# A change to a kernel

A Trainium2 kernel in raw Bass. Each change is traced through the code before it is run; then its result is given, and at the end why.

## The inputs

From the reference program:

~~~python
kernel_name = 'mk_gnn_ffn_d1_gnn_r8_d37eb0'
~~~

The reference program's inputs, by name, type and shape:

~~~text
x: float32 [6250, 256]
src: int32 [100000]
dst: int32 [100000]
L0_gnn_W1: float32 [512, 256]
L0_gnn_g1: float32 [512]
L0_gnn_b1: float32 [512]
L0_gnn_W2: float32 [256, 512]
L0_gnn_g2: float32 [256]
L0_gnn_b2: float32 [256]
L0_ffn_W1: float32 [256, 1024]
L0_ffn_b1: float32 [1024]
L0_ffn_Wg: float32 [1024, 8]
L0_ffn_bg: float32 [8]
L0_ffn_Wd: float32 [8, 1024, 256]
L0_ffn_bd: float32 [8, 256]
~~~

## The kernel

This version passes the check below. Parts that the changes do not touch are left out, as marked.

~~~python
from contextlib import ExitStack
import concourse.bass as bass
from concourse import mybir
F32, F16, I32, F32R = mybir.dt.float32, mybir.dt.float16, mybir.dt.int32, mybir.dt.float32r
ACT = mybir.ActivationFunctionType
ALU = mybir.AluOpType
AX = mybir.AxisListType
P = 128
N, C, IC, HID, NEXP, NE = 6250, 256, 512, 1024, 8, 100000
EPS = 1e-5
NT = -(-N // P)
NP_ = NT * P
LAST = N - (NT - 1) * P
KC, KI, KH = C // P, IC // P, HID // P
WIN = 5
NW = N // WIN
SB = 250
# ... lines 18 to 21 left out
WP, WJ = 125, 10
KEYS = WIN * NT
RING = 5
NTE = -(-NE // P)
# ... lines 26 to 30 left out
T1SCALE = 2048.0
def gnn_ffn_kernel(nc, x, src, dst, w1t, g1, b1, w2t, g2, b2, fw1, fb1, fwg, fbg, fwd, fbd, out, upto=99):
    with ExitStack() as ctx:
        m = Names()
        m.sem = lambda name: ctx.enter_context(nc.semaphore(name))
        base = 16512
        def at(name, off, shape, dt):
            return nc.alloc_sbuf_tensor_at(name, shape, dt, offset=base + off)
        R1, R2, R3, R4, R5 = 0, 52224, 102400, 152576, 177664
        END = 229368 - base
        m.at = at
        m.r1, m.r2, m.r3, m.r4, m.r5 = R1, R2, R3, R4, R5
        m.x = at("x_sb", R3, [P, NT, C], F32)
        m.table1 = at("table1", R1, [P, NT, 2 * C], F16)
        m.table2 = at("table2", R2, [P, NT, 2 * C], F16)
        m.agg1 = at("agg1", R2, [P, KC, NP_], F32)
# ... lines 47 to 49 left out
        m.rows = at("rows", R1, [P, NT, RW], F32)
        m.disB = at("disB", R4, [P, NP_], F32)
# ... lines 52 to 54 left out
        take = Place(m, R5)
# ... lines 56 to 60 left out
        m.id16 = small("id16", [P], F16)
# ... lines 62 to 64 left out
        m.disP = small("disP", [NT], F32)
        m.mean = small("mean", [NT], F32)
        m.rstd = small("rstd", [NT], F32)
# ... lines 68 to 80 left out
        m.beta = small("beta", [KH], F32)
# ... lines 82 to 87 left out
        m.work = take.next
        m.ps = ctx.enter_context(nc.psum_tensor("ps", [P, 8, 512], F32))
# ... lines 90 to 96 left out
        m.s_chain, m.chained = m.sem("chain"), 0
# ... lines 98 to 100 left out
        args.fw1, args.fb1, args.fwg, args.fbg, args.fwd, args.fbd = fw1, fb1, fwg, fbg, fwd, fbd
        m.s_align = [m.sem(f"align_{n}") for n in ("dve", "rowi", "edges", "keyw", "keyt", "spare")]
# ... lines 103 to 105 left out
        m.agg = aggregate_tensors(m)
        aggregate(nc, m, 0, m.table1, m.agg1, T1SCALE)
        if upto < 3: return m
        linear1(nc, m, args)
        if upto < 4: return m
# ... lines 111 to 116 stand in the diff
        return m
class Names:
    pass
class Place:
    def __init__(self, m, start):
        self.m, self.next = m, start
    def __call__(self, name, shape, dt):
        size = mybir.dt.size(dt)
        for n in shape[1:]:
            size *= n
        t = self.m.at(name, self.next, shape, dt)
# ... lines 128 to 134 stand in the diff
        else:
# ... lines 136 to 141 stand in the diff
        srcv = t.edges[:, :, 0:P]
        eng.tensor_tensor(t.dl[:, :, :], dstv, m.w5[:WP, :].unsqueeze(2).to_broadcast([WP, WJ, P]), ALU.subtract).then_inc(t.s_dve, 1)
        eng.tensor_scalar(t.chunk[:, :, :], srcv, 7, None, ALU.arith_shift_right).then_inc(t.s_dve, 1)
        eng.tensor_scalar(t.lowi[:, :, :], srcv, P - 1, None, ALU.bitwise_and).then_inc(t.s_dve, 1)
        eng.wait_ge(t.s_dve, runs * 6 + 4)
        eng.scalar_tensor_tensor(t.keyw[:, :, :], t.dl[:, :, :], float(NT), t.chunk[:, :, :], ALU.mult, ALU.add).then_inc(t.s_keyw, 1)
        eng.tensor_copy(t.lowf[:, :, :], t.lowi[:, :, :]).then_inc(t.s_keyw, 1)
        for b in range(5):
            eng.wait_ge(t.s_keyt, runs * 5 + b + 1)
# ... lines 151 to 156 left out
        eng.wait_ge(t.s_dve, runs * 6 + 6)
    elif name == "gpsimd":
        eng.wait_ge(t.s_rowi, runs + 1)
# ... lines 160 to 163 left out
    elif name == "tensor":
        eng.wait_ge(t.s_keyw, runs * 2 + 2)
        for k in range(2 * WJ):
            b, q = divmod(k, 4)
            from_ = (t.keyw if k < WJ else t.lowf)[:, k % WJ, :]
            ins = eng.transpose(m.ps[:, b, q * WP:(q + 1) * WP], from_, m.id32[:WP, :WP])
            if q == 3:
                ins.then_inc(t.s_keyt, 1)
def align_tensors(m, tag, off):
# ... lines 173 to 175 left out
    t.dl = m.at(f"dl_{tag}", off + 10240, [WP, WJ, P], F32)
    t.chunk = m.at(f"chunk_{tag}", off + 15360, [WP, WJ, P], I32)
    t.lowi = m.at(f"lowi_{tag}", off + 20480, [WP, WJ, P], I32)
    t.keyw = m.at(f"keyw_{tag}", off + 25600, [WP, WJ, P], F32)
    t.lowf = m.at(f"lowf_{tag}", off + 30720, [WP, WJ, P], F32)
    t.rowf = m.at(f"rowf_{tag}", off + 35840, [WP, WJ], F32)
    t.spare = m.at(f"spare_{tag}", off + 35968, [WP, WJ], F32)
    t.rowi = m.at(f"rowi_{tag}", off + 35904, [WP, WJ], I32)
    return t
# ... lines 185 to 190 stand in the diff
    head_i = m.at("head_i", off, [1, NTE], I32)
# ... lines 192 to 197 stand in the diff
    padt = take("padt", [1, 2, EPAD - NE], I32)
    far_f = take("far_f", [1, P], F32)
    nodes, tcnt, rowf = take("nodes", [P, NT], F32), take("tcnt", [P, NT], F32), take("nrowf", [P, NT], F32)
    rowi = take("nrowi", [P, NT], I32)
# ... lines 202 to 208 stand in the diff
    wn, wm = take("win_n", [WP, WJ], F32), take("win_m", [WP, 1], F32)
    lv, lvi = take("lv", [1, 4], F32), take("lvi", [1, 4], I32)
    st, mv, vare = take("ln_st", [P, NT, 6], F32), take("ln_mv", [P, NT, 2], F32), take("vare", [P, NT], F32)
    t = align_tensors(m, "pa", m.r2 + 12544)
    S = m.sem
    s_x, s_heads, s_pads, s_pad_mem, s_copy, s_rows = S("a_x"), S("a_heads"), S("a_pads"), S("a_pad_mem"), S("a_copy"), S("a_rows")
# ... lines 215 to 220 stand in the diff
        def _(sp):
            with nc.allow_non_contiguous_dma("the first dst of each edge tile"):
                sp.dma_start(head_i[0:1, :], bass.AP(a.dst.tensor, 0, [[P, 1], [P, NTE]])).then_inc(s_heads, 16)
# ... lines 224 to 239 left out
            with nc.allow_non_contiguous_dma("batch norm's parameters to partitions"):
                sp.dma_start(m.bn_g1[:, :], a.g1.rearrange("(f p) -> p f", p=P)).then_inc(s_par, 16)
                sp.dma_start(m.bn_b1[:, :], a.b1.rearrange("(f p) -> p f", p=P)).then_inc(s_par, 16)
                sp.dma_start(m.bn_g2[:, :], a.g2.rearrange("(f p) -> p f", p=P)).then_inc(s_par, 16)
                sp.dma_start(m.bn_b2[:, :], a.b2.rearrange("(f p) -> p f", p=P)).then_inc(s_par, 16)
# ... lines 245 to 254 left out
            sp.dma_start(m.disB[:, :], bass.AP(m.dis_dram.tensor, 0, [[0, P], [1, NP_]])).then_inc(s_disB, 16)
            sp.wait_ge(s_par, 64)
# ... lines 257 to 262 stand in the diff
            pool.iota(nodes[:, :], [[P, NT]], base=0, channel_multiplier=1, allow_small_or_imprecise_dtypes=True).then_inc(s_const, 1)
            pool.memset(m.id32[:, :], 0.0).then_inc(s_const, 1)
            pool.memset(m.id16[:, :], 0.0).then_inc(s_const, 1)
            pool.memset(mhalfT[:, :], -0.5).then_inc(s_const, 1)
            pool.wait_ge(s_const, 4)
            for mat in (m.id32, m.id16):
                pool.affine_select(out=mat[:, :], in_=mat[:, :], compare_op=ALU.not_equal, fill=1.0,
                                   base=0, pattern=[[-1, P]], channel_multiplier=1).then_inc(s_const, 1)
            pool.iota(m.iota_r[:, :], [[1, P]], base=0, channel_multiplier=0, allow_small_or_imprecise_dtypes=True).then_inc(s_const, 1)
            pool.iota(m.iota_k[:, :], [[1, KEYS + 1]], base=0, channel_multiplier=0, allow_small_or_imprecise_dtypes=True).then_inc(s_const, 1)
            pool.iota(m.w5[:WP, :], [[WIN, WJ]], base=0, channel_multiplier=WIN * WJ, allow_small_or_imprecise_dtypes=True).then_inc(s_const, 1)
            pool.wait_ge(s_copy, 32)
            pool.wait_ge(s_pads, 48)
            for i in range(NT):
                if i % NG == 0:
                    pool.wait_ge(s_nrow, i // NG + 1)
# ... lines 279 to 287 left out
        def _(pe):
            pe.wait_ge(s_headf, 2)
            for k in range(2):
                pe.matmul(m.ps[:, k, 0:NHALF], m.ones[0:1, :], head_f[0:1, k * NHALF:(k + 1) * NHALF],
                          start=True, stop=True).then_inc(s_headp, 1)
            pe.wait_ge(s_const, 6)
            pe.wait_ge(s_first, 1)
            pe.transpose(m.ps[:NT, 2, 0:P], first[:, :], m.id32[:, :]).then_inc(s_firstT, 1)
            pe.wait_ge(s_deg, 1)
            pe.transpose(m.ps[:, 4, 0:NT], degT[:, :], m.id32[:NT, :NT]).then_inc(s_degP, 1)
            pe.wait_ge(s_wm, 1)
            pe.transpose(m.ps[:1, 3, 0:WP], wm[:, :], m.id32[:WP, :WP]).then_inc(s_wmT, 1)
            pe.wait_ge(s_dis, 1)
            pe.transpose(m.ps[:NT, 5, 0:P], m.disP[:, :], m.id32[:, :]).then_inc(s_disT, 1)
            scales[2](pe)
            align_edges(m, t, pe, "tensor", 0, True)
        @block.vector
        def _(dve):
# ... lines 306 to 314 left out
            dve.wait_ge(s_heads, 16)
            dve.tensor_copy(head_f[:, :], head_i[:, :]).then_inc(s_headf, 1)
# ... lines 317 to 333 stand in the diff
            link(last)
            for i in range(NT):
                last = dve.bn_aggr(mv[:, i, :], st[:, i, :])
            link(last)
            dve.tensor_copy(m.mean[:, :], mv[:, :, 0])
            dve.tensor_scalar(vare[:, :], mv[:, :, 1], EPS, None, ALU.add).then_inc(s_vare, 1)
            dve.wait_ge(s_near, 16 * NT)
            link(dve.tensor_tensor(less[:, :, :], near[:, :, :], nodes[:, :].unsqueeze(2).to_broadcast([P, NT, P]), ALU.is_lt))
            link(dve.tensor_reduce(cnt[:, :], less[:, :, :], AX.X, ALU.add))
            dve.scalar_tensor_tensor(first[:, :], rowf[:, :], float(P), cnt[:, :], ALU.mult, ALU.add).then_inc(s_first, 1)
# ... lines 344 to 347 left out
            dve.tensor_scalar(degT[:, :], degT[:, :], 1.0, None, ALU.add).then_inc(s_deg, 1)
            dve.wait_ge(s_degP, 1)
            dve.tensor_copy(degP[:, :], m.ps[:, 4, 0:NT]).then_inc(s_degP, 1)
# ... lines 351 to 353 left out
            link(dve.scalar_tensor_tensor(wn[:, :], m.row0[:WP, :], float(-ROW), wb[:, 0::WIN], ALU.mult, ALU.add))
# ... lines 355 to 357 left out
            link(dve.tensor_scalar(lv[:, 1:2], lv[:, 0:1], float(P - 1), float(P), ALU.add, ALU.max))
            link(dve.tensor_copy(lvi[:, 0:1], lv[:, 1:2]))
# ... lines 360 to 423 stand in the diff
    g.oh_r, g.oh_k = take("oh_r", [P, RING, GRP, P], F16), take("oh_k", [P, RING, GRP, KEYS + 1], F16)
    g.col_k, g.col_r = take("col_k", [P, 2, WPS], F32), take("col_r", [P, 2, WPS], F32)
    g.part = take("agg_part", [P, KC, SB], F32)
    g.align = align_tensors(m, "agg", m.r3)
    g.s_col = m.sem("agg_col")
    g.s_oh = m.sem("agg_oh")
    g.s_used = m.sem("agg_used")
    g.s_adj = m.sem("agg_adj")
    g.s_half = m.sem("agg_half")
    g.s_part = m.sem("agg_part")
    g.s_evac = m.sem("agg_evac")
    g.s_go = m.sem("agg_go")
    g.s_step = m.sem("agg_step")
    return g
def aggregate(nc, m, second, table, agg, factor):
    a = m.agg
    oh_r, oh_k, col_k, col_r, t = a.oh_r, a.oh_k, a.col_k, a.col_r, a.align
    s_col, s_oh, s_used, s_adj, s_half, s_evac = a.s_col, a.s_oh, a.s_used, a.s_adj, a.s_half, a.s_evac
# ... lines 442 to 478 left out
    def add_half(dve, b, s, h, part):
        cols = bass.ds(s * SB, SB)
# ... lines 481 to 553 left out
    with nc.Block() as block:
        @block.vector
        def _(dve):
            chain_on(m, dve)(dve.memset(m.step16[:, :], 0.0))
            if not second:
                dve.sem_inc(s_evac, KC)
            walk(dve, "vector", v_head, v_step, v_tail)
        @block.tensor
        def _(pe):
            if not second:
                pe.sem_inc(s_used, RING)
                pe.sem_inc(s_half, KC)
            walk(pe, "tensor", t_head, t_step, t_tail)
        @block.scalar
        def _(act):
            if not second:
                act.sem_inc(s_adj, RING)
            walk(act, "scalar", a_head, a_step, a_tail)
        @block.gpsimd
        def _(pool):
            nlev = pool.value_load(m.levels[0:1, 0:1], min_val=1, max_val=NTE + 1)
            with pool.Fori(0, nlev) as level:
                run = pool.snap(level + nlev) if second else level
                with pool.If(nlev > 1):
                    between_levels(pool, "gpsimd", run)
# ... lines 579 to 585 left out
def linear1(nc, m, a):
    take = Place(m, m.work)
# ... lines 588 to 590 left out
    S = m.sem
# ... lines 592 to 596 left out
    cols = lambda s: bass.ds(s * SB, SB)
    with nc.Block() as block:
        @block.sync
        def _(sp):
            sp.dma_start(raw[:, :, :], a.w1t.rearrange("(k p) f -> p k f", p=P)).then_inc(s_raw, 16)
# ... lines 602 to 610 left out
        def _(dve):
# ... lines 612 to 631 left out
        def _(act):
            act.sem_inc(s_h, 4)
            f32r_halves(None, act, raw[:, :, :], w_hi[:, :, :], w_lo[:, :, :], s_raw, 16, s_whi, 1, s_wlo)
            def high(s, par):
                act.wait_ge(s_mm, 2 * s + 2)
                act.activation(u_hi[:, par, :, :], m.agg1[:, :, cols(s)], ACT.Copy).then_inc(s_uhi, 1)
            def evacuate(s, par):
                for q in range(2):
                    act.wait_ge(s_mm, 2 * s + (q + 1 + 4))
                    act.activation(h_of[q][:, :, cols(s)], m.ps[:, 4 * par + 2 * q:4 * par + 2 * q + 2, 0:SB], ACT.Copy).then_inc(s_h, 1)
            def step(s, par, n):
                if n is None or n + 1 < NSB:
                    high(s + 1, 1 - par)
                if n is None or n >= 1:
                    evacuate(s - 1, 1 - par)
            high(0, 0)
            walk(act, step)
            evacuate(NSB - 1, 0)
        @block.tensor
        def _(pe):
            pe.sem_inc(s_mm, 4)
            pe.wait_ge(s_wlo, 1)
            def step(s, par, n):
                pe.wait_ge(s_ulo, s + 1)
                for q in range(2):
                    pe.wait_ge(s_h, 2 * s + (q + 1))
                    for f in (2 * q, 2 * q + 1):
                        for n, (w, u) in enumerate(((w_hi, u_hi), (w_lo, u_hi), (w_hi, u_lo))):
                            for k in range(KC):
                                last = pe.matmul(m.ps[:, 4 * par + f, 0:SB], w[:, k, f * P:(f + 1) * P], u[:, par, k, :],
                                                 start=n == 0 and k == 0, stop=n == 2 and k == KC - 1)
                    last.then_inc(s_mm, 1)
            walk(pe, step)
def chain_on(m, dve):
    def link(ins):
        m.chained += 1
        ins.then_inc(m.s_chain, 1)
        dve.wait_ge(m.s_chain, m.chained)
    return link
def norm1(nc, m, a):
    take = Place(m, m.work)
# ... lines 673 to 675 left out
    take = Place(m, m.r3 - 2048)
# ... lines 677 to 680 left out
    S = m.sem
    s_raw, s_whi, s_wlo, s_ve, s_mh, s_rs = S("e_raw"), S("e_whi"), S("e_wlo"), S("e_ve"), S("e_mh"), S("e_rs")
    s_b, s_bp, s_top, s_topT, s_sc, s_scB = S("e_b"), S("e_bp"), S("e_top"), S("e_topT"), S("e_sc"), S("e_scB")
    with nc.Block() as block:
        @block.sync
        def _(sp):
            sp.dma_start(raw[:, :, :], a.w2t.rearrange("(k p) c -> p k c", p=P)).then_inc(s_raw, 16)
        @block.scalar
        def _(act):
            f32r_halves(None, act, raw[:, :, :], m.w2_hi[:, :, :], m.w2_lo[:, :, :], s_raw, 16, s_whi, 1, s_wlo)
        @block.gpsimd
        def _(pool):
            pool.memset(mh[:, :], -0.5).then_inc(s_mh, 1)
            pool.wait_ge(s_mh, 1)
            pool.wait_ge(s_ve, 1)
            pool.tensor_tensor(rs[:, :], ve[:, :], mh[:, :], ALU.pow).then_inc(s_rs, 1)
        @block.tensor
        def _(pe):
            pe.wait_ge(s_b, 1)
            for c in range(KC):
                for k in range(KI):
                    last = pe.matmul(m.ps[:, 0, c:c + 1], wabs[:, k, c * P:(c + 1) * P], bnd[:, k:k + 1],
                                     start=k == 0, stop=k == KI - 1)
            last.then_inc(s_bp, 1)
            pe.wait_ge(s_top, 1)
            pe.transpose(m.ps[:1, 1, 0:P], top[:, :], m.id32[:, :]).then_inc(s_topT, 1)
            pe.wait_ge(s_sc, 1)
            pe.matmul(m.ps[:, 2, 0:1], m.ones[0:1, :], one[0:1, 3:4], start=True, stop=True).then_inc(s_scB, 1)
        @block.vector
        def _(dve):
# ... lines 711 to 735 left out
def linear2(nc, m, a):
    norm1(nc, m, a)
    take = Place(m, m.work2)
    h_hi, h_lo = take("h_hi", [P, 2, KI, P], F32R), take("h_lo", [P, 2, KI, P], F32R)
    S = m.sem
# ... lines 741 to 756 left out
    with nc.Block() as block:
        @block.vector
        def _(dve):
            dve.sem_inc(s_tlo, 4)
            def split(i, par, pair):
                cols = bass.ds(i * P, P)
# ... lines 763 to 786 left out
        def _(act):
# ... lines 788 to 792 left out
            def high(i, bank):
                act.wait_ge(s_mm, i + (1 + 2))
                act.activation(m.table2[:, bass.ds(i, 1), :C].rearrange("p a c -> p (a c)"), m.ps[:, bank, 0:C], ACT.Copy,
                               scale=m.disP[:, bass.ds(i, 1)]).then_inc(s_thi, 1)
# ... lines 797 to 805 left out
        def _(pe):
            pe.sem_inc(s_mm, 2)
            def step(pe, i, q, pair, n):
                pe.wait_ge(s_split, i + 1)
                pe.wait_ge(s_tlo, i + 1)
                for k, (h, w) in enumerate(((h_hi, m.w2_hi), (h_hi, m.w2_lo), (h_lo, m.w2_hi))):
                    for f in range(KI):
                        last = pe.matmul(m.ps[:, q, 0:C], h[:, q % 2, f, :], w[:, f, :],
                                         start=k == 0 and f == 0, stop=k == 2 and f == KI - 1)
                last.then_inc(s_mm, 1)
            walk(step)(pe)
    self_loops(nc, m, "l2", m.table2, m.agg2, 1.0)
def finish_gnn(nc, m, a):
    x = m.x
    x1 = m.at("x1_sb", m.r2, [P, NT, C], F32)
    take = Place(m, m.work)
    mv2 = take("mv2", [P, KC, 2], F32)
# ... lines 823 to 828 stand in the diff
    ve3, rs3, shift3 = take("ve3", [P, NT], F32), take("rs3", [P, NT], F32), take("shift3", [P, NT], F32)
    S = m.sem
    s_x, s_xt, s_ve, s_mh, s_rs, s_aff, s_v, s_tr, s_sum = (S("g_" + n) for n in ("x", "xt", "ve", "mh", "rs", "aff", "v", "tr", "sum"))
    s_shift, s_xn, s_h, s_x1, s_ve3, s_rs3, s_shift3, s_out = (S("g_" + n) for n in ("shift", "xn", "h", "x1", "ve3", "rs3", "shift3", "out"))
    pairs = [(2 * g, min(2, NT - 2 * g)) for g in range(-(-NT // 2))]
    eights = [(8 * g, min(8, NT - 8 * g)) for g in range(-(-NT // 8))]
    with nc.Block() as block:
        @block.sync
        def _(sp):
            for i in range(6):
                sp.dma_start(x[:, 8 * i:8 * i + 8, :],
# ... lines 840 to 845 stand in the diff
            sp.wait_ge(s_out, 16 * len(eights))
        @block.gpsimd
        def _(pool):
            pool.memset(mh[:, :], -0.5).then_inc(s_mh, 1)
            pool.wait_ge(s_mh, 1)
            pool.wait_ge(s_ve, 1)
            pool.tensor_tensor(rs2[:, :], ve2[:, :], mh[:, :KC], ALU.pow).then_inc(s_rs, 1)
            for q in range(NT // NG):
                t = slice(q * NG, (q + 1) * NG)
                pool.wait_ge(s_ve3, q + 1)
                pool.tensor_tensor(rs3[:, t], ve3[:, t], mh[:, t], ALU.pow).then_inc(s_rs3, 1)
        @block.vector
        def _(dve):
# ... lines 859 to 870 left out
            def add(g):
                t0, k = pairs[g]
                dve.wait_ge(s_xn, g + 1)
                dve.wait_ge(s_tr, g + 1)
                dve.tensor_tensor(xn[:, g % RX, 0:k, :], xn[:, g % RX, 0:k, :],
                                  m.ps[:, g % 4, 0:k * C].rearrange("p (t c) -> p t c", c=C), ALU.add).then_inc(s_h, 1)
            def residual(g):
                t0, k = pairs[g]
                dve.wait_ge(s_h, g + 1)
                dve.scalar_tensor_tensor(x1[:, t0:t0 + k, :], xn[:, g % RX, 0:k, :], 0.0, x[:, t0:t0 + k, :],
                                         ALU.max, ALU.add).then_inc(s_x1, 1)
            def stats(g):
                t0, k = pairs[g]
                dve.wait_ge(s_x1, g + 1)
                for i in range(t0, t0 + k):
                    dve.bn_stats(st3[:, i, :], x1[:, i, :]).then_inc(s_sum, 1)
                    if (i + 1) % NG == 0:
                        t = slice(i + 1 - NG, i + 1)
                        dve.wait_ge(s_sum, i + 1)
                        for n in range(i + 1 - NG, i + 1):
# ... lines 891 to 897 stand in the diff
                dve.wait_ge(s_rs3, q + 1)
                dve.scalar_tensor_tensor(shift3[:, t], mv3[:, t, 0], -1.0, rs3[:, t], ALU.mult, ALU.mult).then_inc(s_shift3, 1)
            for g in range(len(pairs) + 2):
                if g < len(pairs):
                    add(g)
                if 1 <= g <= len(pairs):
# ... lines 904 to 910 stand in the diff
                act.wait_ge(s_shift3, q + 1)
                for i in range(q * NG, (q + 1) * NG):
                    act.activation(m.rows[:, i, 0:C], x1[:, i, :], ACT.Identity, bias=shift3[:, i:i + 1], scale=rs3[:, i:i + 1])
# ... lines 914 to 916 left out
            for g, (t0, k) in enumerate(pairs):
                if g >= RX:
                    act.wait_ge(s_x1, g + 1 - RX)
                for i in range(k):
                    last = act.activation(xn[:, g % RX, i, :], x[:, t0 + i, :], ACT.Identity,
                                          bias=shift[:, t0 + i:t0 + i + 1], scale=m.rstd[:, t0 + i:t0 + i + 1])
                last.then_inc(s_xn, 1)
                if g == 0:
                    act.wait_ge(s_aff, 1)
                for h in range(KC):
                    v = m.agg2[:, h, t0 * P:(t0 + k) * P]
# ... lines 928 to 934 stand in the diff
            for g, (t0, k) in enumerate(pairs):
                pe.wait_ge(s_v, g + 1)
                if g >= 4:
                    pe.wait_ge(s_x1, g - 3)
                for i in range(k):
                    for h in range(KC):
                        last = pe.transpose(m.ps[:, g % 4, i * C + h * P:i * C + (h + 1) * P],
                                            m.agg2[:, h, (t0 + i) * P:(t0 + i + 1) * P], m.id32[:, :])
                last.then_inc(s_tr, 1)
def ffn_scales(m, a):
    raw = m.at("w1f_abs", m.r1 + NP_ * 4, [P, KC, HID], F32)
    wd_raw = m.at("wd_abs", m.r1 + NP_ * 4 + 8192, [P, 2, NEXP, C], F32)
    take = Place(m, m.r1 + NP_ * 4 + 8192 * 3)
    asum, bsum, babs = take("asum", [P, KH], F32), take("bsum", [P, KH], F32), take("babs", [P, KH], F32)
    rb, inv, prod, low = take("rb", [P, KH], F32), take("inv", [P, KH], F32), take("prod", [P, KH], F32), take("low", [P, 1], F32)
    one = take("one_f", [1, 1], F32)
    wg_abs, gsum = take("wg_abs", [P, KH, NEXP], F32), take("gsum", [P, KH], F32)
    S = m.sem
    s_w1, s_b1, s_wd, s_abs, s_free, s_wabs, s_bp, s_low, s_lowT, s_one, s_G = (
        S("h_" + n) for n in ("w1", "b1", "wd", "abs", "free", "wabs", "bp", "low", "lowT", "one", "G"))
    s_wdp = [S("h_wd0"), S("h_wd1")]
    def on_sync(nc, sp):
        sp.dma_start(raw[:, :, :], a.fw1.rearrange("(k p) h -> p k h", p=P)).then_inc(s_w1, 16)
# ... lines 958 to 971 stand in the diff
            for k in range(KC):
                last = pe.matmul(m.ps[:, 0, h:h + 1], raw[:, k, h * P:(h + 1) * P], m.ones[:, 0:1], start=k == 0, stop=k == KC - 1)
# ... lines 974 to 978 left out
    def on_vector(dve):
        link = chain_on(m, dve)
# ... lines 981 to 986 left out
        dve.wait_ge(s_w1, 16)
# ... lines 988 to 1008 left out
def ffn(nc, m, a):
    take = Place(m, m.r2)
    m.wd_hi, m.wd_lo = take("wd_hi", [P, NEXP, KH, C], F16), take("wd_lo", [P, NEXP, KH, C], F16)
    m.w1_hi, m.w1_lo = take("fw1_hi", [P, KC, HID], F32R), take("fw1_lo", [P, KC, HID], F32R)
    m.xt_hi, m.xt_lo = take("xt_hi", [P, 2, KC, 2 * P], F32R), take("xt_lo", [P, 2, KC, 2 * P], F32R)
    m.hf = take("hf", [P, KH, 2 * P], F32)
    m.h_hi, m.h_lo = take("h16_hi", [P, 2, KH, 2 * P], F16), take("h16_lo", [P, 2, KH, 2 * P], F16)
    m.work3 = take.next
    m.hidden = hidden_semaphores(m, "hid")
# ... lines 1018 to 1023 stand in the diff
    u.first = 0
    u.tr = m.sem(f"{tag}_tr")
    u.xthi = m.sem(f"{tag}_xthi")
    u.xt = m.sem(f"{tag}_xt")
# ... lines 1028 to 1033 stand in the diff
def pe_ahead(pe, u):
    pe.sem_inc(u.up, 2 * KH)
    pe.sem_inc(u.done, 2)
def dve_ahead(dve, u):
    dve.sem_inc(u.xt, 1)
    dve.sem_inc(u.split, KH)
def pe_transpose(pe, m, u, i, rows, ntile):
# ... lines 1041 to 1045 left out
def pe_hidden(pe, m, u, i, par, ntile, between):
# ... lines 1047 to 1049 left out
    for h in range(KH):
        pe.wait_ge(u.gelu, i * KH + (h + 1))
# ... lines 1052 to 1058 left out
def act_xt(act, m, u, i, par, ntile):
    i = i + u.first
    act.wait_ge(u.tr, i + 1)
    act.wait_ge(u.up, i * KH + KH)
    act.activation(m.xt_hi[:, par, :, 0:ntile * P],
                   m.ps[:, TBANK, :].rearrange("p (k n) -> p k n", k=KC)[:, :, 0:ntile * P], ACT.Copy).then_inc(u.xthi, 1)
def act_hidden(act, m, u, i, par, ntile, nxt):
# ... lines 1066 to 1071 stand in the diff
        act.wait_ge(u.up, i * KH + (h + 1 + 2 * KH))
        act.wait_ge(u.split, i * KH + (h + 1))
        act.activation(m.hf[:, h, 0:n], m.ps[:, h % UB, 0:n], ACT.Gelu, bias=m.b1f[:, h:h + 1]).then_inc(u.gelu, 1)
# ... lines 1075 to 1080 left out
    high(KH - 1)
def dve_xt(dve, m, u, i, par, ntile):
    i = i + u.first
    dve.wait_ge(u.xthi, i + 1)
    dve.tensor_tensor(m.xt_lo[:, par, :, 0:ntile * P],
                      m.ps[:, TBANK, :].rearrange("p (k n) -> p k n", k=KC)[:, :, 0:ntile * P],
                      m.xt_hi[:, par, :, 0:ntile * P].bitcast(F32), ALU.subtract).then_inc(u.xt, 1)
# ... lines 1088 to 1095 stand in the diff
            dve_xt(dve, m, u, i + 1 - u.first, 1 - par, nxt)
        if h in between:
            between[h]()
REG = 6400
# ... lines 1100 to 1113 stand in the diff
    now = take("now", [P, 2, NEXP], F32)
    sc, best = take("sc", [P, 2, NEXP], F32), take("best", [P, 2], F32)
    oh, ohf = take("oh", [P, 2, 2, NEXP], F16), take("ohf", [P, 2, 2, NEXP], F32)
    rk, slotf, slot = take("rk", [P, 2, NEXP], F32), take("slotf", [P, 2], F32), take("slot", [P, NT], I32)
# ... lines 1118 to 1120 left out
    stage = take("stage", [P, 2, 2, C], F32)
    tv, tb, nt, nti = take("tv", [1, 64], F32), take("tb", [1, NEXP + 1], F32), take("nt", [1, NEXP], F32), take("nti", [1, NEXP], I32)
# ... lines 1123 to 1133 stand in the diff
    def steps(eng, step):
        for i in range(4):
# ... lines 1136 to 1139 left out
        for i in range(NPAIR - 2, NPAIR + 1):
            step(eng, i, i % 2, i)
# ... lines 1142 to 1151 stand in the diff
            sp.wait_ge(s_prob, 1)
            with nc.allow_non_contiguous_dma("each token's probability behind its row of x1"):
                sp.dma_start(m.x1_dram[:, C:C + 1].rearrange("(t p) c -> p t c", p=P), m.probs[:, :].unsqueeze(2)).then_inc(s_store, 16)
            sp.wait_ge(s_store, 16)
        @block.gpsimd
        def _(pool):
            pool.iota(rows[:, :, RW - 1].bitcast(I32), [[P, NT]], base=0, channel_multiplier=1).then_inc(s_const, 1)
# ... lines 1159 to 1162 left out
            pool.affine_select(out=tri[:, :], in_=tri[:, :], compare_op=ALU.is_ge, fill=0.0,
                               base=-1, pattern=[[1, P]], channel_multiplier=-1).then_inc(s_const, 1)
            pool.affine_select(out=valid[:, :], in_=valid[:, :], compare_op=ALU.is_ge, fill=0.0,
                               base=LAST - 1, pattern=[[0, 1]], channel_multiplier=-1).then_inc(s_const, 1)
            pool.iota(prow[:, RW - 1:RW].bitcast(I32), [[0, 1]], base=N, channel_multiplier=0).then_inc(s_const, 1)
            pool.iota(prio[:, :], [[-1, NEXP]], base=NEXP, channel_multiplier=0, allow_small_or_imprecise_dtypes=True).then_inc(s_const, 1)
# ... lines 1169 to 1193 left out
        def _(pe):
# ... lines 1195 to 1236 left out
        def _(act):
            act.sem_inc(u.gelu, UB)
            act.wait_ge(s_w1, 16)
            act.activation(m.w1_hi[:, :, :], w1_raw[:, :, :], ACT.Copy).then_inc(s_w1hi, 1)
            act.wait_ge(s_par, 48)
            act.activation(wg[:, :, 0:NEXP], wg_raw[:, :, :], ACT.Copy).then_inc(s_w1hi, 1)
            act_xt(act, m, u, 0, 0, 2)
            def step(act, i, par, n):
                nxt = 0 if n == NPAIR else 1 if n == NPAIR - 1 else 2
                act_hidden(act, m, u, i, par, 1 if n == NPAIR else 2, nxt)
                if n is not None and n < 4:
                    for k in (2 * n, 2 * n + 1):
                        act.wait_ge(s_wd[k % 2], 16 * (k // 2 + 1))
                        act.activation(m.wd_hi[:, :, k, :], wd_raw[k % 2][:, :, :], ACT.Copy, scale=m.alpha[:, k:k + 1]).then_inc(s_wdhi, 1)
            steps(act, step)
            act.wait_ge(s_oh, NPAIR + 1)
            act.activation(lg[:, 0:NT, :], lg[:, 0:NT, :], ACT.Exp).then_inc(s_ex, 1)
        @block.vector
        def _(dve):
# ... lines 1256 to 1343 left out
def experts(nc, m, a):
    RB4 = 4
    take = Place(m, m.r1)
# ... lines 1347 to 1353 left out
    S = m.sem
# ... lines 1355 to 1360 left out
    with nc.Block() as block:
        @block.sync
        def _(sp):
            def load(i, q):
                for j in range(2):
                    at = sp.value_load(m.tile_row[0:1, bass.ds(2 * i + j, 1)], min_val=0, max_val=NEXP * REG)
                    sp.dma_start(r[:, q, j, :], m.sorted_rows[bass.ds(at, P), :]).then_inc(s_row[q], 16)
            for i in range(RB4):
                load(i, i)
            sp.dma_start(bd[:, :, :].rearrange("p e c -> p (e c)"), bass.AP(a.fbd.tensor, 0, [[0, P], [1, NEXP * C]])).then_inc(s_bd, 16)
            with sp.Fori(1, NPAIR // RB4) as k:
                for q in range(RB4):
                    sp.wait_ge(s_used, k * RB4 + (q + 1 - RB4))
                    load(k * RB4 + q, q)
            sp.wait_ge(s_bd, 16)
        @block.gpsimd
        def _(pool):
# ... lines 1378 to 1395 left out
        def _(pe):
# ... lines 1397 to 1434 left out
        def _(act):
            act_xt(act, m, u, 0, 0, 2)
            steps(act, lambda i, par, nxt, first: act_hidden(act, m, u, i, par, 2, nxt))
        @block.vector
        def _(dve):
# ... lines 1440 to 1483 left out
~~~

## The check

Each version is built for the chip and then run in the instruction-level simulator with its race detector on. The run must end, and the outputs must be finite and agree with the reference within bounds. A version can fail by a data race, a semaphore race, a deadlock, NaN or inf, wrong values, a read of memory that it has not written, or a refusal by the build. The simulator fills memory that was never written with NaN and refuses most reads of bytes that still belong to an earlier tile.

## Change 1, to the kernel above

~~~diff
--- before.py
+++ after.py
@@ -111,6 +111,7 @@
         linear2(nc, m, args)
         aggregate(nc, m, 1, m.table2, m.agg2, 1.0)
         if upto < 5: return m
+        m.gw = gate_weights(m)
         finish_gnn(nc, m, args)
         if upto < 6: return m
         ffn(nc, m, args)
@@ -128,7 +129,7 @@
         self.next += -(-size // 32) * 32
         assert self.next <= self.m.end, (name, self.next - self.m.end)
         return t
-def align_edges(m, t, eng, name, runs, level0):
+def align_edges(m, t, eng, name, runs, level0, meanwhile=None):
     if name == "vector":
         if level0:
             eng.tensor_copy(t.rowf[:, :], m.row0[:WP, :]).then_inc(t.s_dve, 1)
@@ -136,6 +137,8 @@
             eng.tensor_scalar(t.rowf[:, :], m.row0[:WP, :], m.step16[:WP, 0:1], float(PADROW), ALU.add, ALU.min).then_inc(t.s_dve, 1)
         eng.wait_ge(t.s_dve, runs * 6 + 1)
         eng.tensor_copy(t.rowi[:, :], t.rowf[:, :]).then_inc(t.s_rowi, 1)
+        if meanwhile:
+            meanwhile(eng)
         eng.wait_ge(t.s_edges, (runs + 1) * 16 * WJ)
         eng.wait_ge(t.s_spare, runs + 1)
         dstv = t.edges[:, :, P:2 * P]
@@ -185,6 +188,7 @@
 def prepare(nc, m, a):
     NHALF = NTE // 2
     NG = 7
+    ND = 4
     assert NT % NG == 0
     scales = ffn_scales(m, a)
     off = m.r4
@@ -192,6 +196,7 @@
     head_f = m.at("head_f", off + 3136, [1, NTE], F32)
     heads = m.at("heads", off + 6272, [P, NTE], F32)
     junk = m.at("junk", off + 9408, [P, 2, NTE], F16)
+    junk_a = m.at("junk_a", off + 12544, [P, 2, NTE], F16)
     near = m.at("near", 0, [P, NT, P], I32)
     less = m.at("less", m.r2, [P, NT, P], F16)
     take = Place(m, m.work)
@@ -202,7 +207,7 @@
     cnt, first = take("cnt", [P, NT], F32), take("first", [P, NT], F32)
     firstT, nextT = take("firstT", [NT, P], F32), take("nextT", [NT, P], F32)
     degT, disT = take("degT", [NT, P], F32), take("disT", [NT, P], F32)
-    degP = take("degP", [P, NT], F32)
+    degP, nodesm = take("degP", [P, NT], F32), take("nodesm", [P, NT], F32)
     mhalfT = take("mhalfT", [P, P], F32)
     wa, wb = take("win_a", [WP, 5 * WJ], F32), take("win_b", [WP, 5 * WJ], F32)
     wi, wi8 = take("win_i", [WP, WJ], I32), take("win_i8", [WP, WJ], I32)
@@ -215,6 +220,7 @@
     s_const, s_headf, s_headp, s_nrow, s_near, s_first, s_firstT = S("a_const"), S("a_headf"), S("a_headp"), S("a_nrow"), S("a_near"), S("a_first"), S("a_firstT")
     s_firstS, s_fd, s_next, s_deg, s_dis, s_disd, s_disB = S("a_firstS"), S("a_fd"), S("a_next"), S("a_deg"), S("a_dis"), S("a_disd"), S("a_disB")
     s_degP, s_disS = S("a_degP"), S("a_disS")
+    s_heads_b, s_sign, s_signs = S("a_heads_b"), S("a_sign"), S("a_signs")
     s_disT, s_wm, s_wmT, s_vare, s_rstd, s_par, s_xtail = S("a_disT"), S("a_wm"), S("a_wmT"), S("a_vare"), S("a_rstd"), S("a_par"), S("a_xtail")
     with nc.Block() as block:
         @block.sync
@@ -257,6 +263,18 @@
             sp.wait_ge(s_disB, 16)
         @block.scalar
         def _(act):
+            act.wait_ge(s_heads_b, 1)
+            for i in range(NT):
+                if i % NG >= ND:
+                    n = i // NG * (NG - ND) + i % NG - ND
+                    if n >= 2:
+                        act.wait_ge(s_sign, n - 1)
+                    act.activation(junk_a[:, n % 2, :], heads[:, :], ACT.Sign, bias=nodesm[:, i:i + 1], scale=-1.0,
+                                   accum_out=tcnt[:, i:i + 1]).then_inc(s_sign, 1)
+                    if i % NG == NG - 1:
+                        act.wait_ge(s_sign, n + 1)
+                        act.sem_inc(s_signs, 1)
+            act.wait_ge(s_near, 16 * (NT - 2 * NG))
             scales[1](act)
         @block.gpsimd
         def _(pool):
@@ -317,17 +335,22 @@
             dve.wait_ge(s_headp, 2)
             link(dve.tensor_copy(heads[:, :].rearrange("p (k n) -> p k n", k=2), m.ps[:, 0:2, 0:NHALF]))
             dve.wait_ge(s_const, 1)
-            for i in range(NT):
-                if i >= 2:
-                    dve.wait_ge(m.s_chain, m.chained - 1)
-                m.chained += 1
-                dve.tensor_scalar(junk[:, i % 2, :], heads[:, :], nodes[:, i:i + 1], None, ALU.is_lt, ALU.add,
-                                  accum_out=tcnt[:, i:i + 1]).then_inc(m.s_chain, 1)
-                if (i + 1) % NG == 0:
-                    g = slice(i + 1 - NG, i + 1)
-                    dve.wait_ge(m.s_chain, m.chained)
-                    link(dve.tensor_scalar(rowf[:, g], tcnt[:, g], -1.0, 0.0, ALU.add, ALU.max))
-                    dve.tensor_copy(rowi[:, g], rowf[:, g]).then_inc(s_nrow, 1)
+            dve.tensor_scalar(nodesm[:, :], nodes[:, :], -0.5, None, ALU.add).then_inc(s_heads_b, 1)
+            for q in range(NT // NG):
+                for i in range(q * NG, q * NG + ND):
+                    if q or i >= 2:
+                        dve.wait_ge(m.s_chain, m.chained - 1)
+                    m.chained += 1
+                    dve.tensor_scalar(junk[:, m.chained % 2, :], heads[:, :], nodes[:, i:i + 1], None, ALU.is_lt, ALU.add,
+                                      accum_out=tcnt[:, i:i + 1]).then_inc(m.s_chain, 1)
+                mine, acts = slice(q * NG, q * NG + ND), slice(q * NG + ND, (q + 1) * NG)
+                dve.wait_ge(m.s_chain, m.chained)
+                dve.tensor_scalar(rowf[:, mine], tcnt[:, mine], -1.0, 0.0, ALU.add, ALU.max)
+                dve.wait_ge(s_signs, q + 1)
+                link(dve.tensor_scalar(rowf[:, acts], tcnt[:, acts], 0.5, NTE / 2.0 - 1.0, ALU.mult, ALU.add))
+                link(dve.tensor_scalar(rowf[:, acts], rowf[:, acts], 0.0, None, ALU.max))
+                g = slice(q * NG, (q + 1) * NG)
+                dve.tensor_copy(rowi[:, g], rowf[:, g]).then_inc(s_nrow, 1)
             dve.wait_ge(s_x, 16 * 7)
             for i in range(NT):
                 last = dve.bn_stats(st[:, i, :], m.x[:, i, :])
@@ -360,64 +383,90 @@
             link(dve.tensor_scalar(m.levels[0:1, :], lvi[:, 0:1], 7, None, ALU.arith_shift_right))
             dve.wait_ge(s_disT, 1)
             dve.tensor_copy(disT[:, :], m.ps[:NT, 5, 0:P]).then_inc(s_disS, 1)
-            scales[3](dve)
             dve.wait_ge(s_rstd, 1)
-            align_edges(m, t, dve, "vector", 0, True)
+            align_edges(m, t, dve, "vector", 0, True, meanwhile=scales[3])
+def table_groups():
+    return [(4 * g, min(4, NT - 4 * g)) for g in range(-(-NT // 4))]
 def build_table1(nc, m, a):
-    scale = m.at("t1_scale", m.work, [P, NT], F32)
-    xs, xs32 = m.x, m.x
+    scale, shift = m.at("t1_scale", m.work, [P, NT], F32), m.at("t1_shift", m.work + 224, [P, NT], F32)
     s_scale, s_xs, s_hi, s_lo = m.sem("b_scale"), m.sem("b_xs"), m.sem("b_hi"), m.sem("b_lo")
-    groups = [(4 * g, min(4, NT - 4 * g)) for g in range(-(-NT // 4))]
-    def low_half(dve, g):
-        t0, k = groups[g]
-        dve.wait_ge(s_hi, g + 1)
-        dve.tensor_tensor(m.table1[:, t0:t0 + k, C:], xs[:, t0:t0 + k, :], m.table1[:, t0:t0 + k, :C],
-                          ALU.subtract).then_inc(s_lo, 1)
+    s_tr, s_ev = m.sem("l1_tr"), m.sem("l1_ev")
+    groups = table_groups()
+    last = len(groups) - 1
+    ours = [g for g in range(last) if g % 4 == 3]
+    s_xd = m.sem("b_xd")
     with nc.Block() as block:
         @block.vector
         def _(dve):
-            dve.scalar_tensor_tensor(scale[:, :], m.rstd[:, :], T1SCALE, m.disP[:, :], ALU.mult, ALU.mult).then_inc(s_scale, 1)
-            dve.wait_ge(s_scale, 1)
+            link = chain_on(m, dve)
+            link(dve.scalar_tensor_tensor(scale[:, :], m.rstd[:, :], T1SCALE, m.disP[:, :], ALU.mult, ALU.mult))
+            dve.scalar_tensor_tensor(shift[:, :], m.mean[:, :], -1.0, scale[:, :], ALU.mult, ALU.mult).then_inc(s_scale, 1)
             for g, (t0, k) in enumerate(groups):
-                for i in range(t0, t0 + k):
-                    last = dve.tensor_scalar(xs[:, i, :], m.x[:, i, :], m.mean[:, i:i + 1], scale[:, i:i + 1],
-                                             ALU.subtract, ALU.mult)
-                last.then_inc(s_xs, 1)
+                if g + 2 in ours:
+                    t2, k2 = groups[g + 2]
+                    for i in range(t2, t2 + k2):
+                        ins = dve.tensor_scalar(m.x[:, i, :], m.x[:, i, :], m.mean[:, i:i + 1], scale[:, i:i + 1], ALU.subtract, ALU.mult)
+                    ins.then_inc(s_xd, 1)
+                    dve.wait_ge(s_xd, ours.index(g + 2) + 1)
+                dve.wait_ge(s_hi, g + 1)
+                dve.tensor_tensor(m.table1[:, t0:t0 + k, C:], m.x[:, t0:t0 + k, :], m.table1[:, t0:t0 + k, :C],
+                                  ALU.subtract).then_inc(s_lo, 1)
                 if g >= 1:
-                    low_half(dve, g - 1)
-            low_half(dve, len(groups) - 1)
+                    loops_out(dve, m, m.agg1, T1SCALE, g - 1, s_tr, s_ev)
+            loops_out(dve, m, m.agg1, T1SCALE, last, s_tr, s_ev)
         @block.scalar
         def _(act):
+            def normalise(g):
+                t0, k = groups[g]
+                for i in range(t0, t0 + k):
+                    ins = act.activation(m.x[:, i, :], m.x[:, i, :], ACT.Identity, bias=shift[:, i:i + 1], scale=scale[:, i:i + 1])
+                ins.then_inc(s_xs, 1)
+            act.wait_ge(s_scale, 1)
+            normalise(0)
             for g, (t0, k) in enumerate(groups):
-                act.wait_ge(s_xs, g + 1)
-                act.activation(m.table1[:, t0:t0 + k, :C], xs[:, t0:t0 + k, :], ACT.Copy).then_inc(s_hi, 1)
-    self_loops(nc, m, "l1", m.table1, m.agg1, T1SCALE)
+                if g < last and g + 1 not in ours:
+                    normalise(g + 1)
+                if g in ours:
+                    act.wait_ge(s_xd, ours.index(g) + 1)
+                else:
+                    act.wait_ge(s_xs, g + 1 - sum(o < g for o in ours))
+                act.activation(m.table1[:, t0:t0 + k, :C], m.x[:, t0:t0 + k, :], ACT.Copy).then_inc(s_hi, 1)
+        @block.tensor
+        def _(pe):
+            for g in range(len(groups)):
+                pe.wait_ge(s_lo, g + 1)
+                loops_in(pe, m, m.table1, g, s_tr, s_ev)
+def loops_in(pe, m, table, g, s_tr, s_ev):
+    t0, k = table_groups()[g]
+    for h in range(KC):
+        n = g * KC + h
+        if n >= 8:
+            pe.wait_ge(s_ev, n - 7)
+        for i in range(k):
+            for half in range(2):
+                last = pe.matmul(m.ps[:, n % 8, i * P:(i + 1) * P],
+                                 table[:, t0 + i, half * C + h * P:half * C + (h + 1) * P], m.id16[:, :],
+                                 start=half == 0, stop=half == 1)
+        last.then_inc(s_tr, 1)
+def loops_out(dve, m, agg, factor, g, s_tr, s_ev):
+    t0, k = table_groups()[g]
+    cols = slice(t0 * P, (t0 + k) * P)
+    for h in range(KC):
+        n = g * KC + h
+        dve.wait_ge(s_tr, n + 1)
+        dve.scalar_tensor_tensor(agg[:, h, cols], m.ps[:, n % 8, 0:k * P], 1.0 / factor, m.disB[:, cols],
+                                 ALU.mult, ALU.mult).then_inc(s_ev, 1)
 def self_loops(nc, m, tag, table, agg, factor):
     s_tr, s_ev = m.sem(f"{tag}_tr"), m.sem(f"{tag}_ev")
-    groups = [(4 * g, min(4, NT - 4 * g)) for g in range(-(-NT // 4))]
     with nc.Block() as block:
         @block.tensor
         def _(pe):
-            for g, (t0, k) in enumerate(groups):
-                for h in range(KC):
-                    n = g * KC + h
-                    if n >= 8:
-                        pe.wait_ge(s_ev, n - 7)
-                    for i in range(k):
-                        for half in range(2):
-                            last = pe.matmul(m.ps[:, n % 8, i * P:(i + 1) * P],
-                                             table[:, t0 + i, half * C + h * P:half * C + (h + 1) * P], m.id16[:, :],
-                                             start=half == 0, stop=half == 1)
-                    last.then_inc(s_tr, 1)
+            for g in range(len(table_groups())):
+                loops_in(pe, m, table, g, s_tr, s_ev)
         @block.vector
         def _(dve):
-            for g, (t0, k) in enumerate(groups):
-                for h in range(KC):
-                    n = g * KC + h
-                    cols = slice(t0 * P, (t0 + k) * P)
-                    dve.wait_ge(s_tr, n + 1)
-                    dve.scalar_tensor_tensor(agg[:, h, cols], m.ps[:, n % 8, 0:k * P], 1.0 / factor, m.disB[:, cols],
-                                             ALU.mult, ALU.mult).then_inc(s_ev, 1)
+            for g in range(len(table_groups())):
+                loops_out(dve, m, agg, factor, g, s_tr, s_ev)
 def aggregate_tensors(m):
     take = Place(m, m.work)
     g = Names()
@@ -823,6 +872,7 @@
     e2, ve2, mh, rs2 = take("e2", [P, 1], F32), take("ve2", [P, KC], F32), take("mh2", [P, NT], F32), take("rs2", [P, KC], F32)
     a2, b2, tmp = take("a2", [P, KC], F32), take("b2c", [P, KC], F32), take("tmp2", [P, KC], F32)
     shift = take("shift", [P, NT], F32)
+    ACTQ = 3
     RX, NG = 4, 7
     xn = take("xn", [P, RX, 2, C], F32)
     st3, mv3 = take("st3", [P, NT, 6], F32), take("mv3", [P, NT, 2], F32)
@@ -840,6 +890,11 @@
                              a.x[1024 * i:1024 * (i + 1), :].rearrange("(t p) c -> p t c", p=P)).then_inc(s_x, 16)
             sp.wait_ge(s_xt, 1)
             sp.dma_start(x[:LAST, NT - 1, :], a.x[(NT - 1) * P:N, :]).then_inc(s_x, 16)
+            gw = m.gw
+            sp.dma_start(gw.w1_raw[:, :, :], a.fw1.rearrange("(k p) h -> p k h", p=P)).then_inc(gw.s_w1, 16)
+            sp.dma_start(gw.wg_raw[:, :, :], a.fwg.rearrange("(k p) e -> p k e", p=P)).then_inc(gw.s_par, 16)
+            sp.dma_start(gw.bg[:, :], bass.AP(a.fbg.tensor, 0, [[0, P], [1, NEXP]])).then_inc(gw.s_par, 16)
+            sp.dma_start(gw.wd_raw0[:, :, :], a.fwd[:, 0:P, :].rearrange("e p c -> p e c")).then_inc(gw.s_wd0, 16)
             for t0, k in eights:
                 sp.wait_ge(s_x1, (t0 + k + 1) // 2)
                 sp.dma_start(m.x1_dram[t0 * P:(t0 + k) * P, 0:C].rearrange("(t p) c -> p t c", p=P), x1[:, t0:t0 + k, :]).then_inc(s_out, 16)
@@ -891,7 +946,7 @@
                             last = dve.bn_aggr(mv3[:, n, :], st3[:, n, :])
                         link(last)
                         dve.tensor_scalar(ve3[:, t], mv3[:, t, 1], EPS, None, ALU.add).then_inc(s_ve3, 1)
-                        if i + 1 > NG:
+                        if NG < i + 1 <= NG * (ACTQ + 1):
                             shifts((i + 1) // NG - 2)
             def shifts(q):
                 t = slice(q * NG, (q + 1) * NG)
@@ -904,7 +959,10 @@
                     residual(g - 1)
                 if g >= 2:
                     stats(g - 2)
-            shifts(NT // NG - 1)
+            dve.wait_ge(s_tr, len(pairs))
+            dve.wait_ge(s_rs3, NT // NG)
+            for i in range(ACTQ * NG, NT):
+                dve.tensor_scalar(m.rows[:, i, 0:C], x1[:, i, :], mv3[:, i, 0:1], rs3[:, i:i + 1], ALU.subtract, ALU.mult)
         @block.scalar
         def _(act):
             def normalise(q):
@@ -928,7 +986,7 @@
                     last = act.activation(v, v, ACT.Identity, bias=b2[:, h:h + 1], scale=a2[:, h:h + 1])
                 last.then_inc(s_v, 1)
             act.wait_ge(s_tr, len(pairs))
-            for q in range(NT // NG):
+            for q in range(ACTQ):
                 normalise(q)
         @block.tensor
         def _(pe):
@@ -958,14 +1016,17 @@
         with nc.allow_non_contiguous_dma("the bias of the hidden units to partitions"):
             sp.dma_start(m.b1f[:, :], a.fb1.rearrange("(k p) -> p k", p=P)).then_inc(s_b1, 16)
         sp.dma_start(wg_abs[:, :, :], a.fwg.rearrange("(k p) e -> p k e", p=P)).then_inc(s_b1, 16)
-        for k in range(KH):
-            if k >= 2:
-                sp.wait_ge(s_free, k - 1)
-            sp.dma_start(wd_raw[:, k % 2, :, :], a.fwd[:, k * P:(k + 1) * P, :].rearrange("e p c -> p e c")).then_inc(s_wdp[k % 2], 16)
     def on_scalar(act):
+        def load(k):
+            act.dma_start(wd_raw[:, k % 2, :, :], a.fwd[:, k * P:(k + 1) * P, :].rearrange("e p c -> p e c")).then_inc(s_wdp[k % 2], 16)
+        load(0)
+        load(1)
         for k in range(KH):
             act.wait_ge(s_wdp[k % 2], 16 * (k // 2 + 1))
             act.activation(wd_raw[:, k % 2, :, :], wd_raw[:, k % 2, :, :], ACT.Abs, accum_out=asum[:, k:k + 1]).then_inc(s_free, 1)
+            if k + 2 < KH:
+                act.wait_ge(s_free, k + 1)
+                load(k + 2)
     def on_tensor(pe):
         pe.wait_ge(s_wabs, 1)
         for h in range(KH):
@@ -1018,6 +1079,7 @@
     gate(nc, m, a)
     experts(nc, m, a)
 UB = 4
+DVE_HIGH = (2, 6)
 TBANK = 4
 def hidden_semaphores(m, tag):
     u = Names()
@@ -1028,6 +1090,7 @@
     u.up = m.sem(f"{tag}_up")
     u.gelu = m.sem(f"{tag}_gelu")
     u.hi = m.sem(f"{tag}_hi")
+    u.own = m.sem(f"{tag}_own")
     u.split = m.sem(f"{tag}_split")
     u.done = m.sem(f"{tag}_done")
     return u
@@ -1066,6 +1129,8 @@
     n = ntile * P
     i = i + u.first
     def high(h):
+        if h in DVE_HIGH:
+            return
         act.wait_ge(u.gelu, i * KH + (h + 1 + UB))
         act.activation(m.h_hi[:, par, h, 0:n], m.hf[:, h, 0:n], ACT.Copy, scale=m.beta[:, h:h + 1]).then_inc(u.hi, 1)
     for h in range(KH):
@@ -1088,8 +1153,15 @@
 def dve_hidden(dve, m, u, i, par, ntile, nxt, between={}):
     n = ntile * P
     i = i + u.first
+    highs = 0
     for h in range(KH):
-        dve.wait_ge(u.hi, i * KH + (h + 1))
+        if h in DVE_HIGH:
+            dve.wait_ge(u.gelu, i * KH + (h + 1 + UB))
+            dve.tensor_scalar(m.h_hi[:, par, h, 0:n], m.hf[:, h, 0:n], m.beta[:, h:h + 1], None, ALU.mult).then_inc(u.own, 1)
+            dve.wait_ge(u.own, i * len(DVE_HIGH) + (DVE_HIGH.index(h) + 1))
+        else:
+            highs += 1
+            dve.wait_ge(u.hi, i * (KH - len(DVE_HIGH)) + highs)
         dve.scalar_tensor_tensor(m.h_lo[:, par, h, 0:n], m.hf[:, h, 0:n], m.beta[:, h:h + 1], m.h_hi[:, par, h, 0:n],
                                  ALU.mult, ALU.subtract).then_inc(u.split, 1)
         if h == 3 and nxt:
@@ -1100,14 +1172,22 @@
 MAXT = 56
 assert MAXT * P >= N + NEXP * (P - 1) - P + 1 and REG >= NP_ + P
 RW = C + 1
+def gate_weights(m):
+    g = Names()
+    g.w1_raw = m.at("fw1_raw", m.r4, [P, KC, HID], F32)
+    g.wg_raw = m.at("wg_raw", m.r4 + 8192, [P, KH, NEXP], F32)
+    g.wd_raw0 = m.at("wd_raw0", m.r5 - 8192 - 512, [P, NEXP, C], F32)
+    g.bg = m.at("bgB", m.r5 - 512, [P, NEXP], F32)
+    g.s_w1, g.s_par, g.s_wd0 = m.sem("i_w1"), m.sem("i_par"), m.sem("i_wd0")
+    return g
 def gate(nc, m, a):
     rows = m.rows
-    w1_raw = m.at("fw1_raw", m.work3 - 16384, [P, KC, HID], F32)
-    wd_raw = (m.at("wd_raw0", m.work3, [P, NEXP, C], F32), m.at("wd_raw1", m.work, [P, NEXP, C], F32))
-    assert m.work3 + 8192 <= m.r5
+    w1_raw, wg_raw, bg = m.gw.w1_raw, m.gw.wg_raw, m.gw.bg
+    s_w1, s_par = m.gw.s_w1, m.gw.s_par
+    wd_raw = (m.gw.wd_raw0, m.at("wd_raw1", m.work, [P, NEXP, C], F32))
+    assert m.work3 <= m.r5 - 8192 - 512
     take = Place(m, m.work + 8192)
-    wg_raw, wg = take("wg_raw", [P, KH, NEXP], F32), take("wg", [P, KH, 2 * NEXP], F16)
-    bg = take("bgB", [P, NEXP], F32)
+    wg = take("wg", [P, KH, 2 * NEXP], F16)
     tri, ones16 = take("tri", [P, P], F16), take("ones16", [P, P], F16)
     prio, run = take("prio", [P, NEXP], F32), take("run", [P, NEXP], F32)
     lg, mx = take("lg", [P, NT + 1, NEXP], F32), take("mx", [P, 2], F32)
@@ -1123,11 +1203,11 @@
     te, tr_, tq, tf = take("te", [1, 64], F32), take("tr_", [1, 64], F32), take("tq", [1, 64], F32), take("tf", [1, 64], F32)
     u = m.hidden
     S = m.sem
-    (s_w1, s_w1hi, s_w1lo, s_par, s_wdhi, s_wdfree, s_const, s_oh, s_rk, s_slot, s_scat,
+    (s_w1hi, s_w1lo, s_wdhi, s_wdfree, s_const, s_oh, s_rk, s_slot, s_scat,
      s_init, s_choose, s_place, s_lgfree, s_pads, s_stage, s_ex, s_prob, s_store) = (S("i_" + n) for n in (
-         "w1", "w1hi", "w1lo", "par", "wdhi", "wdfree", "const", "oh", "rk", "slot", "scat",
+         "w1hi", "w1lo", "wdhi", "wdfree", "const", "oh", "rk", "slot", "scat",
          "init", "choose", "place", "lgfree", "pads", "stage", "ex", "prob", "store"))
-    s_wd = (S("i_wd0"), S("i_wd1"))
+    s_wd = (m.gw.s_wd0, S("i_wd1"))
     NPAIR = NT // 2
     LB, RB = (5, 7), 6
     tiles = lambda i: 1 if i == NPAIR else 2
@@ -1142,10 +1222,7 @@
     with nc.Block() as block:
         @block.sync
         def _(sp):
-            sp.dma_start(w1_raw[:, :, :], a.fw1.rearrange("(k p) h -> p k h", p=P)).then_inc(s_w1, 16)
-            sp.dma_start(wg_raw[:, :, :], a.fwg.rearrange("(k p) e -> p k e", p=P)).then_inc(s_par, 16)
-            sp.dma_start(bg[:, :], bass.AP(a.fbg.tensor, 0, [[0, P], [1, NEXP]])).then_inc(s_par, 16)
-            for k in range(KH):
+            for k in range(1, KH):
                 if k >= 2:
                     sp.wait_ge(s_wdfree, k - 1)
                 sp.dma_start(wd_raw[k % 2][:, :, :], a.fwd[:, k * P:(k + 1) * P, :].rearrange("e p c -> p e c")).then_inc(s_wd[k % 2], 16)
~~~

### Trace

1. Hunks in order.
 - Top level: `m.gw = gate_weights(m)` before `finish_gnn`.
 - `align_edges`: optional `meanwhile` after the `rowi` copy.
 - `prepare`: `junk_a`, `nodesm`, `a_heads_b`, `a_sign`, `a_signs`; ACT counts 3 of every 7 node tiles; ACT waits on `s_near`; `scales[3]` moves into `meanwhile`.
 - `build_table1`: normalising mostly on ACT, groups 3, 7, 11 on DVE; self loops of layer 1 join the block.
 - `finish_gnn`: four weight DMAs on SP; DVE writes rows 21 to 48 instead of ACT.
 - `ffn_scales`: `wd_raw` DMAs move from SP to ACT.
 - Hidden layer: DVE makes `h_hi` for h = 2, 6, with semaphore `own`.
 - `gate`: raw weights at new addresses, loads from k = 1.

2. Does `junk_a` hit live bytes? `junk` at +9408 holds 2*782*2 = 3128 bytes, ending at 12536; `junk_a` runs from 12544 to 15672 in R4. That lies inside `disB` (25088 bytes), filled later. The last ACT write is followed by `act.wait_ge(s_sign, n + 1)` and `act.sem_inc(s_signs, 1)`; DVE waits `s_signs` 7 before the degree work that leads to `disB`. Ordered.

3. ACT loop: i = 4, 5, 6 give n = 0, 1, 2; i = 11 gives n = 3; i = 48 gives n = 20. Slot n % 2 was last used by n-2, and `wait_ge(s_sign, n - 1)` covers that one. `heads` and `nodesm` come through `s_heads_b`, attached to the `nodesm` write after the linked `heads` copy. The sum of Sign(node - 0.5 - head) is 2c - 782, never with a zero term; times 0.5 plus 390 gives c - 1. The arithmetic is exact in fp32.

4. DVE half: with chain value c, instruction c+1 takes slot (c+1) % 2, whose last user is at most c-1, which is waited. At q = 0, i = 0 and 1 need no wait. `rowf[:, mine]` has no increment, but two linked DVE instructions follow before `rowi` is copied, the form used by `bn_aggr` and `link(last)` as well. Columns 4+3 times 7 make 49. `s_nrow` still reaches 7.

5. `act.wait_ge(s_near, 16 * (NT - 2 * NG))` is 560 of 784. Can different DMA increments meet it? Pool issues group 5 once `s_nrow` is 6, without waiting for earlier gathers, so increments of later gathers may count among the 560. The Trainium skill's DMA page says an intermediate value does not tell which bytes landed. What does the wait protect? After it ACT loads `wd_raw`, at r1 + 33280 to 49664, while `near` covers 0 to 25088. Nothing ACT then touches was written by a gather, and DVE still waits `16 * NT` before reading `near`. No data depends on it; the wait is only a delay. Whether the race detector objects to a partial count that guards nothing is not settled by the printed lines. This stays open as the chief risk.

6. ACT `load(k)`: load(0) and load(1) go to separate slots; load(k+2) follows `wait_ge(s_free, k + 1)`, so the Abs of k has completed. Each parity semaphore has one DMA in flight, so 16, 32, 48, 64 are exact. ACT may issue DMAs by HWDGE. The gathers do not depend on this part of ACT, hence no cycle.

7. `meanwhile=scales[3]`: `s_rowi` is given before it, so Pool can fetch edges into r2 + 12544 upward, away from r1. PE runs `scales[2]` before the align transposes, and those wait for `s_keyw`, which DVE gives after the scales. PSUM banks are therefore not shared at once. The chain counter is traced in DVE order.

8. `build_table1`: `scale` is 196 bytes, `shift` sits at +224. `link` orders scale before shift; `s_scale` follows. Thirteen groups, last of one tile. ACT at g = 4 waits `s_xs` 5 - 1 = 4, and groups 0, 1, 2, 4 have been normalised. At g = 12 it waits 13 - 3 = 10, the total. Group 3 is written by DVE at its g = 1, needing only `s_hi` 1 beforehand, which ACT gives early. At g = 9 DVE writes group 11, having finished group 8; ACT reaches g = 11 without needing more. No cycle.

9. Loops in that block: PE waits `s_lo` g+1; DVE drains group g-1 after low half g. PE for n = 8 (group 4) waits `s_ev` 1, given by group 0, drained at DVE's g = 1. The last, n = 25, waits 18. Banks n % 8 are reused only after evacuation. `agg1` occupies 52224 to 102400, `table1` 0 to 50176, `x` from 102400: disjoint.

10. Weight preload: `fw1_raw` 152576 to 160768, `wg_raw` to 161024, `wd_raw0` 168960 to 177152, `bg` up to 177184. These replace `disB`, whose last shown use is before `finish_gnn`'s block. `x` ends at 152576 and `x1` at 102400. Do later tensors cover them? `ffn` takes 114688 bytes from 52224, so `work3` is 166912, at most 168960. `h_hi` is 150528 to 158720 and `h_lo` 158720 to 166912, so both raw weights lie under hidden tensors, with `wg_raw` under `h_lo`.

11. First write of `h_hi` or `h_lo` against those reads: ACT copies `w1_raw` and `wg_raw` before `act_xt`, hence before any gelu; `h_lo` on DVE waits for gelu-derived signals. PE's first up product needs the low half of w1, so DVE's read of `w1_raw` precedes gelu. DVE's read of `wg_raw` is in left-out lines; the same gelu-derived signals order it before `h_lo` if `s_w1lo` is given behind it.

12. `s_wd`: k = 0 is preloaded on `s_wd0`; the loop's k = 2 waits `s_wdfree` 1, giving 32 for ACT's k = 2. `s_par` still gains the same two 16s under one name; the third comes from a left-out line.

13. Rows: shifts run at i+1 = 14, 21, 28 for q = 0, 1, 2, matching `range(ACTQ)`. DVE waits all `s_tr` (25) and `s_rs3` 7 before i = 21; `mv3` is linked, and `x1` was waited in `stats`. ACT writes 0 to 20, DVE 21 to 48. Nothing overlaps.

14. Hidden: ACT gives 6 `hi` per step; DVE waits `i * 6 + highs`, up to 6. For h = 2 it waits gelu `i*8 + 7`, the threshold ACT used with the 4 ahead. `own` waits `2i + 1`, `2i + 2`. ACT overwrites `hf` only after `split`, which follows. Writing `h_hi` after gelu inherits the order ACT's write had. Any PE wait on `hi` would be in left-out lines; none is printed.

15. Weighing: every data access traced is ordered. The riskiest new access is the raw weights under `h_hi` and `h_lo`, closed by the gelu waits behind `s_w1lo` and the ACT copies. The partial `s_near` count in step 5 is a possible semaphore race but guards no bytes. The forecast is a pass, with C as the likeliest failure.

Verdict before the run: it passes the check (chance of passing: 66 in 100).

### Result

The version failed with a semaphore race.

~~~text
SemaphoreRace: Activation (I-243) waits for semaphore $130 a_near >= 560, which can be met by Pool (I-294) (incremented it to 16), Pool (I-297) (incremented it to 32), Pool (I-300) (incremented it to 48), Pool (I-303) (incremented it to 64), Pool (I-306) (incremented it to 80), Pool (I-309) (incremented it to 96), Pool (I-312) (incremented it to 112), Pool (I-316) (incremented it to 128), Pool (I-319) (incremented it to 144), Pool (I-322) (incremented it to 160), Pool (I-325) (incremented it to 176), Pool (I-328) (incremented it to 192), Pool (I-331) (incremented it to 208), Pool (I-334) (incremented it to 224), Pool (I-338) (incremented it to 240), Pool (I-341) (incremented it to 256), Pool (I-344) (incremented it to 272), Pool (I-347) (incremented it to 288), Pool (I-350) (incremented it to 304), Pool (I-353) (incremented it to 320), Pool (I-356) (incremented it to 336), Pool (I-360) (
~~~

## Trying a fix

Step 5 found it: Activation's wait for `a_near` >= 560 counts 35 of 49 gathers' increments while later ones may already land; the message, cut short, lists Pool's increments. Waiting for all 784 leaves none uncounted and keeps the weights' loads behind the gathers.

~~~diff
--- before.py
+++ after.py
@@ -275,5 +275,5 @@
                         act.wait_ge(s_sign, n + 1)
                         act.sem_inc(s_signs, 1)
-            act.wait_ge(s_near, 16 * (NT - 2 * NG))
+            act.wait_ge(s_near, 16 * NT)
             scales[1](act)
         @block.gpsimd
~~~

At 784 every one of the 49 gathers must have landed, as in the vector engine's existing wait, so no uncounted increment remains. The gathers need `s_nrow` 7 and thus `s_signs` 7, both given without the scalar engine passing this wait, so no cycle is printed. The remaining risk is a second fault hidden by this one, in the shared hidden-layer work or the moved weight loads, whose users are partly left out. Chance of passing: 84 in 100.

The patched version passed the check.

The run confirms that the full count removes the semaphore race and that no second fault shows in this check; the patched version was not run on a chip. The patch cures the fault: one threshold changes and the rest of the change stays. It gives up the early release of ACT, so the `wd_raw` loads can no longer overlap the last 14 gathers; no printed data access needs that order. No other printed line needs the same mending.

## Why change 1 failed

For a wait for at least a count, an increment left uncounted that can stand in for a counted one is safe only if it is ordered after the wait or after the increments that the wait counted; by the report, the increments of the last 14 gathers are neither. The lines that issue the gathers are left out and the message is cut short, so this is read from the report, from the printed `pool.wait_ge(s_nrow, i // NG + 1)` and from the pass at 784. The Trainium skill's DMA page gives the reason: DMAs in flight on one semaphore can together fill an earlier threshold. Before the change the printed lines held only DVE's wait for the full total. Among printed lines an early release would shift only timing.

The trace in hindsight. Step 5 saw that increments of later gathers may count and left open whether the detector objects. Step 15 went wrong in its judgement: it let the fact that the count "guards no bytes" carry the forecast to a pass. The assumption not checked was that a wait must protect data to count as a semaphore race. The check lists a semaphore race apart from a data race.

Step 14 says that `hf` is overwritten only after `split`; the line `act.wait_ge(u.split, i * KH + (h + 1))`, with KH given ahead, supports that. The exact counts of 16 to 64 in step 6 hold, since each slot has one DMA in flight.

To carry over. When a change adds a wait for at least a count on a shared semaphore, check that each increment it does not count is ordered after the wait or after the increments it counts; where one is ordered after neither and can stand in for a counted one, it is a semaphore race under this check even if the wait guards no data.
